# A change to a kernel

A Trainium2 kernel in raw Bass for eight cores. Each change is traced through the code before it is run; then its result is given, and at the end why.

## The inputs

The reference program's inputs, by name, type and shape, before any split over the cores:

~~~text
x: float32 [8, 64, 512]
ctx_1024: float32 [8, 1024, 256]
L0_xattn_Wq: float32 [512, 2048]
L0_xattn_Wk: float32 [256, 2048]
L0_xattn_Wv: float32 [256, 2048]
L0_xattn_Wo: float32 [2048, 512]
L0_xattn_gq: float32 [128]
L0_xattn_gk: float32 [128]
L0_attn_W_in: float32 [512, 512]
L0_attn_W_gate: float32 [2048, 512]
L0_attn_b_gate: float32 [2048]
L0_attn_rms_w: float32 [128]
L0_attn_W_out: float32 [512, 512]
L0_ffn_attn_norm_w: float32 [512]
L0_ffn_q_w: float32 [2048, 512]
L0_ffn_k_w: float32 [512, 512]
L0_ffn_v_w: float32 [512, 512]
L0_ffn_o_w: float32 [512, 2048]
L0_ffn_q_norm_w: float32 [128]
L0_ffn_k_norm_w: float32 [128]
L0_ffn_ffn_norm_w: float32 [512]
L0_ffn_gate_w: float32 [8, 512]
L0_ffn_wg: float32 [8, 352, 512]
L0_ffn_wu: float32 [8, 352, 512]
L0_ffn_wd: float32 [8, 512, 352]
L1_xattn_Wq: float32 [512, 512]
L1_xattn_bq: float32 [512]
L1_xattn_Wk: float32 [256, 512]
L1_xattn_bk: float32 [512]
L1_xattn_Wv: float32 [256, 512]
L1_xattn_bv: float32 [512]
L1_xattn_Wkv_dca: float32 [256, 1024]
L1_xattn_bkv_dca: float32 [1024]
L1_xattn_qn_w: float32 [32]
L1_xattn_qn_b: float32 [32]
L1_xattn_kn_w: float32 [32]
L1_xattn_kn_b: float32 [32]
L1_xattn_kn_dca_w: float32 [32]
L1_xattn_kn_dca_b: float32 [32]
L1_xattn_Wo: float32 [512, 512]
L1_xattn_bo: float32 [512]
L1_attn_wq: float32 [512, 512]
L1_attn_bq: float32 [512]
L1_attn_wk: float32 [512, 512]
L1_attn_bk: float32 [512]
L1_attn_wv: float32 [512, 512]
L1_attn_bv: float32 [512]
L1_attn_wo: float32 [512, 512]
L1_attn_bo: float32 [512]
L1_ffn_ln_w: float32 [512]
L1_ffn_ln_b: float32 [512]
L1_ffn_W1: float32 [2048, 512]
L1_ffn_b1: float32 [2048]
L1_ffn_W2: float32 [512, 2048]
L1_ffn_b2: float32 [512]
~~~

## The kernel

This version passes the check below. Parts that the changes do not touch are left out, as marked.

~~~python
from contextlib import ExitStack
import concourse.bass as bass
import numpy as np
from concourse import mybir
F32 = mybir.dt.float32
F32R = mybir.dt.float32r
BF16 = mybir.dt.bfloat16
I32 = mybir.dt.int32
ALU = mybir.AluOpType
ACT = mybir.ActivationFunctionType
AX = mybir.AxisListType
CORES = 8
P = 128
T, D = 64, 512
FC = D // P
KEYS, C = 1024, 256
KT, CC = KEYS // P, C // P
H = 16
# ... lines 19 to 27 left out
NH = 4
# ... lines 29 to 35 stand in the diff
MXB = 32
ROUNDER = 1.5 * 2.0 ** 23
# ... lines 38 to 44 stand in the diff
    def __init__(self, sem):
# ... lines 46 to 50 left out
class Kit:
    def __init__(self, nc, dram):
        self.nc, self.dram = nc, dram
        self.buf, self.loaded = {}, {}
# ... lines 55 to 65 left out
    def ps(self, name, shape, ctx, dt=F32):
        return ctx.enter_context(self.nc.psum_tensor("ps_" + name, shape, dt))
    def load(self, sp, name, src=None, dst=None, as_name=None):
        key = as_name or name
        self.loaded[key] = self.nc.alloc_semaphore("loaded_" + key)
        sp.dma_start(self.buf[name][:] if dst is None else dst,
                     self.dram[name] if src is None else src).then_inc(self.loaded[key], 16)
    def arrived(self, eng, *names):
        for name in names:
            self.used.add(name)
            eng.wait_ge(self.loaded[name], 16)
def place(k, ctx, buffers):
    nc = k.nc
    base, top = -(-nc.sbuf_base // 64) * 64, nc.sbuf_top
    ctx.enter_context(nc.sbuf_tensor("sb_all", [P, (top - base) // 4 - 16], F32))
# ... lines 81 to 84 left out
        for name, _, _, first, last in sorted(buffers, key=order):
# ... lines 86 to 98 left out
        k.buf[name] = nc.alloc_sbuf_tensor_at("sb_" + name, list(shape), dt, offset=at_of[name])
def memory():
    return [
# ... lines 102 to 125 left out
        ("att0_zmax", [P, 2, 512], F32, B_ATT0, B_ATT0),
# ... lines 127 to 133 stand in the diff
        ("cell_rows", [P, 2, 512], F32, B_CELL, B_CELL),
        ("l0a_xp_rows", [P, DH], F32, B_CELL, B_CELL),
        ("l0a_xp", [P, FC, T], F32, B_CELL, B_CELL),
        ("l0a_gates", [P, 4, NH, T], F32, B_CELL, B_CELL),
# ... lines 138 to 145 stand in the diff
        ("l0f_hidden", [T, D], F32, B_CAUSAL, B_CAUSAL),
        ("l0f_qk", [P, H + G, T], F32, B_CAUSAL, B_CAUSAL),
# ... lines 148 to 158 left out
        ("l0f_route_small", [P, 4], F32, B_EXPERTS, B_EXPERTS),
        ("l0f_before", [P, E, E], F32, B_CAUSAL, B_EXPERTS),
# ... lines 161 to 169 stand in the diff
        ("l1f_w2T", [P, 4 * FC, D], BF16, B_EXPERTS, B_MX),
        ("l1f_ident", [P, P], BF16, B_EXPERTS, B_MX),
# ... lines 172 to 237 left out
def shared_rooms(k):
# ... lines 239 to 250 left out
    spaces = [b[f"wqk_room{i}"][:] for i in range(2)]
    b["l0f_wqk"] = [spaces[f // 2][:, (f % 2) * 2560:(f % 2 + 1) * 2560] for f in range(FC)]
    for i, space in enumerate(spaces):
# ... lines 254 to 269 stand in the diff
    if value > 0:
        eng.wait_ge(sem, value)
def rsqrt(k, dve, y, v, t):
    nv, link = k.nc.vector, k.dve.link
# ... lines 274 to 289 left out
    nv, link = k.nc.vector, k.dve.link
# ... lines 291 to 304 left out
    nv, link = k.nc.vector, k.dve.link
# ... lines 306 to 317 left out
def products(pe, out, pairs):
    for n, (lhsT, rhs) in enumerate(pairs):
        last = pe.matmul(out, lhsT, rhs, start=(n == 0), stop=(n == len(pairs) - 1))
    return last
def split_pairs(a, b):
    return [(a[0], b[0]), (a[0], b[1]), (a[1], b[0])]
def keep_warm(k, pe, bank, n):
    ident = k.buf["ident"][:]
    for _ in range(n):
        pe.matmul(bank[:, 0:2 * P], ident, ident.unsqueeze(1).to_broadcast([P, 2, P]), start=True, stop=True)
def tokens_to_features(k, pe, out, xn):
    for f in range(FC):
        last = pe.transpose(out[:, f * T:(f + 1) * T], xn[:, f * P:(f + 1) * P], k.buf["ident"][0:T, 0:T])
# ... lines 331 to 333 left out
        for half in range(2):
# ... lines 335 to 341 left out
    for half in range(2):
        last = nv.tensor_tensor(x[:, half * DH:(half + 1) * DH], x[:, half * DH:(half + 1) * DH], bank[half * T:(half + 1) * T, 0:DH], ALU.add)
# ... lines 344 to 346 left out
        last = pe.transpose(out[:, i * P:(i + 1) * P], rows[:, i * P:(i + 1) * P], k.buf["ident"][:])
# ... lines 348 to 352 left out
def attend0_block(k):
    nc, b = k.nc, k.buf
    with ExitStack() as ctx:
        ps = k.ps("att0", [P, 8, 512], ctx)
        ps_x, ps_q, ps_qT = ps[:, 4, :], ps[:, 4:6, :], ps[:, 6:8, :]
# ... lines 358 to 360 left out
        S = lambda what: k.sem("att0_" + what)
# ... lines 362 to 367 left out
        scores_done, scaled, maxed, top_turned, top_ready, top_read, spread = (
            S("scores_done"), S("scaled"), S("maxed"), S("top_turned"), S("top_ready"), S("top_read"), S("spread"))
# ... lines 370 to 372 left out
        z, zmax, top, rk = b["att0_z"], b["att0_zmax"], b["att0_top"], b["rk0"]
# ... lines 374 to 379 left out
        def slot(half, t):
            return ps[:, 4 + t % 4, :] if half == 0 else ps[:, t % 2, :]
# ... lines 382 to 388 left out
                def load(*names):
                    for name in names:
                        k.load(sp, name, dst=b[name])
# ... lines 392 to 456 left out
                def spread_max(half):
                    pe.wait_ge(top_ready, half + 1)
                    for i in range(4):
                        last = pe.matmul(ps_max[half][:, i * P:(i + 1) * P], top[:, half, i:i + 1].to_broadcast([P, P]), b["ident"][:], start=True, stop=True)
                    last.then_inc(spread, 1)
# ... lines 462 to 575 left out
                    nv.tensor_tensor(tl[:, q], b["ctxT"][:, q], th[:, q].bitcast(F32), ALU.subtract).then_inc(ctx_split, 1)
# ... lines 577 to 600 left out
                def lower(half, t):
                    if t == 0:
                        dve.wait_ge(spread, half + 1)
                    nv.tensor_tensor(z[:, half, t, :], z[:, half, t, :], ps_max[half], ALU.subtract).then_inc(lowered, 1)
# ... lines 605 to 656 left out
def cell_block(k):
    nc, b = k.nc, k.buf
    with ExitStack() as ctx:
# ... lines 660 to 662 left out
        ps_x = k.ps("l0a_xT", [P, 512], ctx)
        ps_ms = k.ps("l0a_ms", [P, 512], ctx)
        ps_warm = k.ps("cell_warm", [P, 512], ctx)
        S = lambda what: k.sem("cell_" + what)
        values_done, values_stored, values_turned, heads_ready, out_done = (
# ... lines 668 to 674 left out
        with nc.Block() as block:
            @block.sync
            def _(sp):
                for name in ("l1x_wk", "l1x_bk", "l0f_aux", "l0f_gate_w"):
                    k.load(sp, name)
                for i in range(2):
# ... lines 681 to 691 stand in the diff
            @block.tensor
            def _(pe):
                k.arrived(pe, "l0x_wv")
                for n in range(2):
# ... lines 696 to 702 left out
                    last.then_inc(values_done, 1)
                for n in range(2):
                    pe.wait_ge(values_stored, n + 1)
# ... lines 706 to 811 left out
def load_expert(k, sp, e):
    slot = e % SLOTS
    k.load(sp, "l0f_up", k.dram["l0f_up"][e], k.buf[f"l0f_up{slot}"][:], f"up{e}")
    k.load(sp, "l0f_down", k.dram["l0f_down"][e], k.buf[f"l0f_down{slot}"][:], f"down{e}")
def load_part(k, sp, i):
    k.load(sp, "l1f_part", k.dram["l1f_w"][i], k.buf[f"l1f_part{i % PART_SLOTS}"][:], f"part{i}")
def exponents(k, dve, i):
    nv, link = k.nc.vector, k.dve.link
# ... lines 820 to 824 left out
    link(dve, nv.tensor_scalar(top[:].bitcast(I32), top[:].bitcast(I32), 0x7F800000, None, ALU.bitwise_and))
# ... lines 826 to 831 stand in the diff
# ... lines 832 to 838 left out
def round_part(k, act, steps, i):
# ... lines 840 to 842 left out
    k.nc.scalar.activation(raw, raw, ACT.Identity, bias=rounders[:, 0:1]).then_inc(steps.shifted, 1)
    act.wait_ge(steps.shifted, i + 1)
    k.nc.scalar.activation(raw, raw, ACT.Relu, bias=rounders[:, 1:2], scale=-1.0).then_inc(steps.rounded, 1)
def causal_block(k, steps):
# ... lines 847 to 849 left out
    with ExitStack() as ctx:
        ps_q = k.ps("l0f_qk", [P, 3, 512], ctx)
        ps_v = k.ps("l0f_v", [P, 512], ctx)
        ps_r = k.ps("l0f_swapped", [P, 3, 512], ctx)
        ps_x = k.ps("l0f_x", [P, 512], ctx)
        S = lambda what: k.sem("l0f_" + what)
        const_ready, zeroed = S("const_ready"), S("const_zeroed")
        xn_ready, xT_done, xT_ready = S("xn_ready"), S("xT_done"), S("xT_ready")
        qk_done, stored, squared, qk_turned, scaled, v_done, v_ready, rooted = (
# ... lines 859 to 863 left out
# ... lines 864 to 869 stand in the diff
# ... lines 870 to 878 left out
# ... lines 879 to 893 stand in the diff
                swap, mask, before = b["l0f_swap"], b["l0f_mask"], b["l0f_before"]
# ... lines 895 to 898 left out
                ng.memset(before[:], 1.0).then_inc(zeroed, 1)
# ... lines 900 to 917 left out
                for i in range(2):
# ... lines 919 to 932 stand in the diff
                pe.wait_ge(dca_read, 1)
                for n, (first, last) in enumerate(parts):
# ... lines 935 to 937 left out
                for n, (first, last) in enumerate(parts):
                    pe.wait_ge(scaled, n + 1)
                    pe.wait_ge(squared, n + 1)
# ... lines 941 to 947 stand in the diff
# ... lines 948 to 950 left out
# ... lines 951 to 968 stand in the diff
                                     probT[:, 2 * g:2 * g + 2, :].rearrange("p a n -> p (a n)"), start=True, stop=True)
# ... lines 970 to 982 stand in the diff
                    for r in range(first, last):
                        done = activation(squares[:, r], ps_q[:, n, (r - first) * P:(r - first + 1) * P], ACT.Square, accum_out=root[:, 0, r:r + 1])
                    done.then_inc(squared, 1)
                act.wait_ge(v_done, 1)
# ... lines 987 to 1006 stand in the diff
# ... lines 1007 to 1013 left out
                nv.tensor_tensor(b["xT"][:], flat(ps_x), over(w_norm[0], T), ALU.mult).then_inc(xT_ready, 1)
# ... lines 1015 to 1017 left out
                link(dve, nv.tensor_tensor(key[:], ps_r[0:DCA, 2, :], b["l1x_bk_dca"][:], ALU.add))
# ... lines 1019 to 1061 left out
    nv, link = k.nc.vector, k.dve.link
    p, n = x.shape[0], x.shape[1]
    top, inverse = small[0:p, 0, 0:n], small[0:p, 1, 0:n]
    over = lambda v: v.unsqueeze(2).to_broadcast([p, n, MXB])
    link(dve, nv.tensor_reduce(top, x, AX.X, ALU.max, apply_absolute_value=True))
# ... lines 1067 to 1075 left out
def experts_block(k, steps):
    nc, b = k.nc, k.buf
    with ExitStack() as ctx:
        ps_u = k.ps("l0f_up", [P, 2, 512], ctx)
        ps_i = k.ps("l0f_innerT", [P, 512], ctx).rearrange("p (a n) -> p a n", a=2)
        ps_t = k.ps("l1f_scales", [P, 512], ctx)
        ps_d = k.ps("l0f_down", [P, 512], ctx)
        ps_w = k.ps("l1f_wT", [P, 4, 4, P], ctx, BF16)
        ps_l = k.ps("l0f_logits", [P, 512], ctx)
        S = lambda what: k.sem("moe_" + what)
        up_done, tanh_done, gated, inner_ready, inner_turned, innerT_ready, down_done = (
            S("up_done"), S("tanh_done"), S("gated"), S("inner_ready"), S("inner_turned"), S("innerT_ready"), S("down_done"))
# ... lines 1088 to 1094 stand in the diff
        ident16, w1T, w2T = b["l1f_ident"], b["l1f_w1T"], b["l1f_w2T"]
# ... lines 1096 to 1099 left out
        over = lambda v: v.unsqueeze(2).to_broadcast([P, PART // MXB, MXB])
        with nc.Block() as block:
            @block.sync
            def _(sp):
# ... lines 1104 to 1121 stand in the diff
                for i in range(2, PARTS):
# ... lines 1123 to 1127 left out
            def _(pe):
                def up(e):
                    k.arrived(pe, f"up{e}")
                    wait(pe, inner_ready, e - 1)
                    packed(pe, ps_u[:, e % 2, 0:I], b["l0f_h2T"], up_cols(e), FC, (0, I), I).then_inc(up_done, 1)
                def turn_inner(e):
                    pe.wait_ge(inner_ready, e + 1)
                    wait(pe, innerT_ready, e)
# ... lines 1136 to 1138 left out
                def down(e):
# ... lines 1140 to 1145 left out
                    last.then_inc(down_done, 1)
                def turn_part(i):
                    pe.wait_ge(part_done, i + 1)
                    wait(pe, stored, i)
                    for r in range(4):
                        for c in range(4):
                            dst = ps_w[:, c, r, :] if i < 4 else ps_w[:, r, c, :]
                            last = pe.transpose(dst, quant[i % 2][:, (4 * r + c) * P:(4 * r + c + 1) * P], ident16[:])
# ... lines 1154 to 1160 stand in the diff
                k.arrived(pe, "l0f_gate_w")
# ... lines 1162 to 1165 left out
                for e in range(E):
# ... lines 1167 to 1169 left out
                    if e + 2 < E:
                        up(e + 2)
# ... lines 1172 to 1181 stand in the diff
                def store_part(i):
                    act.wait_ge(turned, i + 1)
                    if i < 4:
                        dst, src = w1T[:, :, i * D:(i + 1) * D], ps_w[:].rearrange("p c r n -> p c (r n)")
                    else:
                        dst, src = w2T[:, :, (i - 4) * P:(i - 3) * P], ps_w[:].rearrange("p r c n -> p (r c) n")
                    activation(dst, src, ACT.Identity).then_inc(stored, 1)
                activation(ident16[:], b["ident"][:], ACT.Identity).then_inc(ident_copied, 1)
                def square_keys(t):
                    act.wait_ge(keys_stored, t + 1)
                    wait(act, keys_summed, t)
# ... lines 1193 to 1200 left out
                for e in range(E):
# ... lines 1202 to 1204 left out
                    wait(act, down_done, e - 1)
                    activation(innerT[:, e % 2], ps_i[0:IR, e % 2, 0:2 * P].rearrange("p (j n) -> p j n", j=2), ACT.Identity).then_inc(innerT_ready, 1)
# ... lines 1207 to 1210 left out
                    if e:
# ... lines 1212 to 1221 stand in the diff
                def finish(i):
                    dve.wait_ge(steps.rounded, i + 1)
                    wait(dve, scale_ready, i - 1)
                    wait(dve, turned, i - 1)
# ... lines 1226 to 1251 left out
                def store_keys(t):
                    dve.wait_ge(keys_done, t + 1)
                    nv.tensor_tensor(b["l1x_keys"][:, t, :], ps_l[:], b["l1x_bk"][:], ALU.add).then_inc(keys_stored, 1)
# ... lines 1255 to 1278 left out
                store_keys(KT - 1)
# ... lines 1280 to 1287 stand in the diff
    ss, rk = k.buf["l1x_ss"], k.buf["l1x_rk"]
# ... lines 1289 to 1295 left out
    nv, link = k.nc.vector, k.dve.link
# ... lines 1297 to 1309 left out
def attend1_block(k):
    nc, b = k.nc, k.buf
    with ExitStack() as ctx:
        ps = k.ps("l1x", [P, 8, 512], ctx)
        ps_q, ps_x, ps_dca, ps_d = ps[:, 2, :], ps[:, 3, :], ps[:, 6, :], ps[:, 7, :]
        ps_a, ps_top = ps[:, 0, :], ps[:, 2, :]
        ps_max = [ps[:, 3, :], ps[:, 4, :]]
# ... lines 1317 to 1327 stand in the diff
        dca_scores, dca_shifted, dca_exp, dca_prob, pT_done, pT_ready, d_done, own_ready = (
            S("dca_scores"), S("dca_shifted"), S("dca_exp"), S("dca_prob"), S("dca_pT_done"), S("dca_pT_ready"), S("d_done"), S("own_ready"))
        scores_done, copied, maxed, top_turned, top_read, top_ready, spread = (
            S("scores_done"), S("copied"), S("maxed"), S("top_turned"), S("top_read"), S("top_ready"), S("spread"))
        lowered, exp_done, values_done, added, sums_done = S("lowered"), S("exp_done"), S("values_done"), S("added"), S("sums_done")
        q, a, tmp, small, apart, prob = b["l1x_q"], b["l1x_a"], b["l1x_tmp"], b["l1x_small"], b["l1x_keys_apart"], b["l1x_prob"]
        keys, keyT, values, rows, z, zmax = b["l1x_keys"], b["l1x_keyT"], b["l1x_values"], b["l1x_rows_apart"], b["l1x_z"], b["l1x_zmax"]
# ... lines 1335 to 1342 stand in the diff
        def rows_part(j):
            part = slice(HD1 * j, HD1 * (j + 1))
            return halves_first(rows[part, :, j, :]), turned(ps_a[part])
        def slot(half, i):
            banks = score_banks[half]
            return ps[:, banks[i % len(banks)], :]
        with nc.Block() as block:
# ... lines 1350 to 1354 left out
            def _(pool):
# ... lines 1356 to 1365 left out
                for half, many in enumerate((KT, first_late)):
                    for i in range(1, many):
                        pool.wait_ge(exp_done, half * KT + i + 1)
                        wait(pool, added, half * (KT - 1) + i - 1)
                        first = z[:, half, order[0], :] if i == 1 else total[:, half, :]
# ... lines 1371 to 1380 stand in the diff
                        pe.wait_ge(normed, (t - KT // 2) // 2 + 1)
                    wait(pe, keyT_ready, i - 1)
                    turn(k, pe, ps[:, 4 + i % 2, :], keys[:, t, :], HC).then_inc(keyT_done, 1)
                def scores(half, i):
                    t, n = order[i], half * KT + i
# ... lines 1386 to 1393 stand in the diff
                    last.then_inc(scores_done, 1)
                def turn_max(half):
                    pe.wait_ge(maxed, (half + 1) * (KT - 1))
                    wait(pe, top_read, half)
                    turn(k, pe, ps_top, zmax[:, half, :], 4).then_inc(top_turned, 1)
                def spread_max(half):
                    pe.wait_ge(top_ready, half + 1)
                    for i in range(4):
                        last = pe.matmul(ps_max[half][:, cut(i)], top[:, half, i:i + 1].to_broadcast([P, P]), b["ident"][:], start=True, stop=True)
                    last.then_inc(spread, 1)
                def weigh(half, i):
# ... lines 1405 to 1411 left out
                    if i == KT - 1:
                        last.then_inc(values_done, 1)
# ... lines 1414 to 1420 left out
                tokens_to_features(k, pe, ps_x, b["xn"]).then_inc(xT_done, 1)
# ... lines 1422 to 1452 stand in the diff
                        for side in range(2):
                            last = pe.transpose(ps_dca[:, side * T:(side + 1) * T], prob[:, 8 * side:8 * side + 8, :].rearrange("p h n -> p (h n)"),
                                                b["ident"][0:T, 0:T])
# ... lines 1456 to 1462 stand in the diff
                        last.then_inc(d_done, 1)
# ... lines 1464 to 1468 left out
                for i in range(2, KT):
                    scores(1, i)
# ... lines 1471 to 1483 stand in the diff
                add_up(1, total[:, 1, :], False, True)
# ... lines 1485 to 1493 stand in the diff
                def copy_scores(half, i):
                    act.wait_ge(scores_done, half * KT + i + 1)
                    bias = mask[:, 0:1] if order[i] == 0 else 0.0
                    activation(z[:, half, order[i], :], slot(half, i), ACT.Identity, bias=bias).then_inc(copied, 1)
                def exponentials(half, i):
                    act.wait_ge(lowered, half * KT + i + 1)
# ... lines 1500 to 1509 stand in the diff
                    last = activation(*rows_part(j), ACT.Identity)
# ... lines 1511 to 1523 stand in the diff
                    if i == 5:
                        act.wait_ge(pT_done, 1)
                        activation(b["l1x_dca_pT"][:], ps_dca[:, 0:2 * T].rearrange("p (a n) -> p a n", a=2), ACT.Identity).then_inc(pT_ready, 1)
# ... lines 1527 to 1535 left out
            def _(dve):
# ... lines 1537 to 1540 left out
                def highest(half, i):
# ... lines 1542 to 1548 stand in the diff
                    dve.wait_ge(top_ready, half + 1)
                    dve.sem_inc(top_read, 1)
                def lower(half, i):
                    if i == 0:
                        dve.wait_ge(spread, half + 1)
                    nv.tensor_tensor(z[:, half, order[i], :], z[:, half, order[i], :], ps_max[half], ALU.subtract).then_inc(lowered, 1)
                def join(half):
                    dve.wait_ge(values_done, half + 1)
# ... lines 1557 to 1566 left out
                link(dve, nv.tensor_tensor(q[:], ps_q[:, 0:DH], b["l1x_bq"][:], ALU.add))
# ... lines 1568 to 1579 left out
                nv.tensor_tensor(by_head(b["l1x_dca_values"][:]), by_head(ps_dca), b["l1x_own"][:].unsqueeze(2).to_broadcast([P, H, HD1]),
                                 ALU.mult).then_inc(dv_ready, 1)
# ... lines 1582 to 1593 left out
                        nv.tensor_tensor(prob[:], prob[:], over(small[0:T, 3, :]), ALU.mult).then_inc(dca_prob, 1)
# ... lines 1595 to 1606 stand in the diff
                join(0)
                join(1)
def linear_block(k):
    nc, b = k.nc, k.buf
    VW = P + 4
    with ExitStack() as ctx:
        ps_o = k.ps("lin_o", [P, 512], ctx)
        ps_v = k.ps("lin_v", [P, 512], ctx)
        ps_d = k.ps("lin_d", [P, 512], ctx)
        ps_q = k.ps("lin_q", [P, 512], ctx)
        ps_x = k.ps("lin_x", [P, 512], ctx)
        ps_k = k.ps("lin_k", [P, 512], ctx)
        ps_kv = k.ps("lin_kv", [P, 2, 512], ctx)
        S = lambda what: k.sem("lin_" + what)
        out_done = S("out_done")
        xn_ready, xT_done, xT_ready = S("xn_ready"), S("xT_done"), S("xT_ready")
        k_done, v_done, q_done, k_biased, k_low, k_exp, keys_ready = S("k_done"), S("v_done"), S("q_done"), S("k_biased"), S("k_low"), S("k_exp"), S("keys_ready")
# ... lines 1624 to 1626 left out
        heads, keys, keys_exp, values, kv, rows = b["l1x_heads"], b["l1a_keys"], b["l1a_keys_exp"], b["l1a_values"], b["l1a_kv"], b["l1a_rows"]
# ... lines 1628 to 1727 left out
def mx_block(k):
    nc, b = k.nc, k.buf
    with ExitStack() as ctx:
# ... lines 1731 to 1735 left out
        S = lambda what: k.sem("l1f_" + what)
# ... lines 1737 to 1923 left out
    dram = {name: nc.dram_tensor("in_" + name, a.shape, mybir.dt.from_np(a.dtype), kind="ExternalInput").ap()
            for name, a in {**shared, **own[0]}.items()}
# ... lines 1926 to 1930 left out
~~~

## The check

Each version is built for the chip and then run in the instruction-level simulator with its race detector on. The run must end, and the outputs must be finite and agree with the reference within bounds. A version can fail by a data race, a semaphore race, a deadlock, NaN or inf, wrong values, a read of memory that it has not written, or a refusal by the build. The simulator fills memory that was never written with NaN and refuses most reads of bytes that still belong to an earlier tile.

## Change 1, to the kernel above

~~~diff
--- before.py
+++ after.py
@@ -29,7 +29,7 @@
 E, I = 8, 352
 IH = I // 2
 IC, IR = 4, I // 4
-SLOTS, EARLY = 5, 3
+SLOTS, EARLY = 4, 2
 DH = D // 2
 LOWEST = -3.0e38
 THIRD_ORDER = 3.0 / 8.0
@@ -38,7 +38,6 @@
 PARTS, PART = 8, 4 * D
 PART_SLOTS = 3
 HF = 4 * D // 2
-EARLY_VALUES = 2
 HC = H // 4
 (B_ATT0, B_CELL, B_CAUSAL, B_EXPERTS, B_ATT1, B_LINEAR, B_MX) = range(7)
 class Steps:
@@ -127,7 +126,7 @@
         ("att0_top", [P, 2, 4], F32, B_ATT0, B_ATT0),
         ("l0x_share", [P, PAIRS], F32, B_ATT0, B_CELL),
         ("means0", [P, CC, H, T], F32, B_ATT0, B_CELL),
-        ("ctxT1", [P, CC, KEYS], F32, B_EXPERTS, B_ATT1),
+        ("ctxT1", [P, CC, KEYS], F32, B_CELL, B_EXPERTS),
         ("l0x_heads", [P, H, T], F32, B_CELL, B_CELL),
         ("l0a_b_gate", [P, 4 * NH], F32, B_ATT0, B_CELL),
         ("l0a_rms_w", [P, 1], F32, B_ATT0, B_CELL),
@@ -138,8 +137,12 @@
         ("l0a_cell", [P, NH, T], F32, B_CELL, B_CELL),
         ("l0a_square", [P, NH, T], F32, B_CELL, B_CELL),
         ("l0a_ms", [T, 3, NH], F32, B_CELL, B_CELL),
-        ("wqk_room0", [P, 5120], F32, B_CELL, B_ATT1),
-        ("wqk_room1", [P, 5120], F32, B_CELL, B_ATT1),
+        ("wqk_room0", [P, 5120], F32, B_CELL, B_EXPERTS),
+        ("wqk_room1", [P, 5120], F32, B_CELL, B_EXPERTS),
+        ("l1x_values", [P, KT, D], F32, B_CAUSAL, B_ATT1),
+        ("l1x_wv", [P, CC, D], F32, B_CELL, B_CAUSAL),
+        ("l1x_ss", [P, KT, H], F32, B_EXPERTS, B_ATT1),
+        ("l1x_rk", [P, KT, H], F32, B_EXPERTS, B_ATT1),
         ("l0f_wv_room", [P, 2048], F32, B_CELL, B_EXPERTS),
         ("l0f_aux", [P, 2 * FC + 2 + 2 * T], F32, B_CELL, B_CAUSAL),
         ("l0f_gate_w", [P, FC, E], F32, B_CELL, B_EXPERTS),
@@ -161,9 +164,9 @@
         ("l0f_shares", [P, E], F32, B_EXPERTS, B_EXPERTS),
         ("l0f_inner", [P, 2, IH], F32, B_EXPERTS, B_EXPERTS),
         ("l0f_innerT", [IR, 2, 2, P], F32, B_EXPERTS, B_EXPERTS),
-    ] + [(f"l0f_up{i}", [P, FC, 2 * I], F32, B_CAUSAL if i else B_CELL, B_EXPERTS) for i in range(EARLY)
-    ] + [(f"l1f_part{i}", [P, PART], F32, B_CAUSAL, B_EXPERTS) for i in range(2)
-    ] + [(f"l0f_down{i}", [IR, IC, D], F32, B_CAUSAL if i else B_CELL, B_EXPERTS) for i in range(EARLY)
+    ] + [(f"up_room{i}", [P, FC * 2 * I], F32, B_CAUSAL, B_ATT1) for i in range(EARLY)
+    ] + [(f"l1f_part{i}", [P, PART], F32, B_EXPERTS if i else B_CAUSAL, B_EXPERTS) for i in (0, 2)
+    ] + [(f"l0f_down{i}", [IR, IC, D], F32, B_CAUSAL, B_EXPERTS) for i in range(EARLY)
     ] + [(f"l1f_part_q{i}", [P, PART], BF16, B_EXPERTS, B_EXPERTS) for i in range(2)
     ] + [(f"l1f_{what}{i}", [P, PART // MXB], F32, B_CAUSAL, B_EXPERTS) for i in range(2) for what in ("part_top", "part_inverse")] + [
         ("l1f_w1T", [P, FC, 4 * D], BF16, B_EXPERTS, B_MX),
@@ -254,16 +257,17 @@
         b[f"l0f_up{EARLY + i}"] = space[:, 0:2816].rearrange("p (f n) -> p f n", f=FC)
         b[f"l0f_down{EARLY + i}"] = space[0:IR, 2816:4864].rearrange("p (c n) -> p c n", c=IC)
     b["l0f_wv"] = b["l0f_wv_room"][:].rearrange("p (f n) -> p f n", f=FC)
-    b["l1f_part2"] = b["l0f_wv_room"][:]
-    b["l1x_wq"] = spaces[0][:, 0:2048].rearrange("p (f n) -> p f n", f=FC)
-    b["l1x_wv"], b["l1x_wdv"] = [spaces[0][:, i * 1024:(i + 1) * 1024].rearrange("p (c n) -> p c n", c=CC) for i in (2, 3)]
-    b["l1x_ss"], b["l1x_rk"] = [spaces[0][:, 4864 + i * KT * H:4864 + (i + 1) * KT * H].rearrange("p (t h) -> p t h", h=H) for i in range(2)]
-    b["l1x_values"] = spaces[1][:, 0:KT * D].rearrange("p (t n) -> p t n", n=D)
+    b["l1f_part1"] = b["l0f_wv_room"][:]
+    ups = [b[f"up_room{i}"][:] for i in range(EARLY)]
+    for i, up in enumerate(ups):
+        b[f"l0f_up{i}"] = up.rearrange("p (f n) -> p f n", f=FC)
+    b["l1x_wq"] = ups[0][:, 0:2048].rearrange("p (f n) -> p f n", f=FC)
+    b["l1x_bq"] = ups[0][:, 2048:2048 + DH]
+    b["l1x_ctx_rep"] = ups[0][:, 2304:2560].rearrange("p (c h n) -> p c h n", c=CC, h=8)
+    b["l1x_wdv"] = ups[1][:, 0:1024].rearrange("p (c n) -> p c n", c=CC)
     b["l0f_above"] = spaces[1][:, 4864:4992].rearrange("p (a e n) -> p a e n", a=2, e=E)
     b["l1x_rk_early"] = spaces[1][:, 4992:5120].rearrange("p (t h) -> p t h", h=H)
     b["l1x_rk_late"] = b["l1x_tmp"][:, 0:KT * H].rearrange("p (t h) -> p t h", h=H)
-    b["l1x_bq"] = spaces[0][:, 4096:4096 + DH]
-    b["l1x_ctx_rep"] = spaces[0][:, 4352:4608].rearrange("p (c h n) -> p c h n", c=CC, h=8)
     b["l0x_wkT"] = b["l0x_fold_room"][:].rearrange("p (h n) -> p h n", h=H)
     b["l0a_w_in"], b["l0a_w_out"] = [b["l0x_fold_room"][:, i * 2048:(i + 1) * 2048].rearrange("p (f n) -> p f n", f=FC) for i in range(2)]
 def wait(eng, sem, value):
@@ -681,11 +685,13 @@
                     k.load(sp, "l0f_wqk", k.dram["l0f_wqk"][:, 2 * i:2 * i + 2, :],
                            b[f"wqk_room{i}"][:].rearrange("p (f n) -> p f n", f=2), f"l0f_wqk{i}")
                 k.load(sp, "l0f_wv", dst=b["l0f_wv"])
-                for name in ("l1x_ctx_dca", "l1x_wdk", "l1x_bk_dca", "l1x_norm_vecs"):
+                for name in ("l1x_ctx_dca", "l1x_wdk", "l1x_wv"):
+                    k.load(sp, name)
+                k.load(sp, "ctxT1", k.dram["ctxT"])
+                for name in ("l1x_bk_dca", "l1x_norm_vecs"):
                     k.load(sp, name)
                 sp.wait_ge(out_done, 1)
                 k.load(sp, "l0f_wo", dst=b["l0f_wo"])
-                load_expert(k, sp, 0)
             @block.gpsimd
             def _(pool):
                 k.clear_spent()
@@ -826,6 +832,8 @@
     return nv.tensor_scalar(inverse[:].bitcast(I32), top[:].bitcast(I32), -1.0, float(260 << 23), ALU.mult, ALU.add)
 def block_scale(k, i, out):
     return k.nc.vector.tensor_scalar(out, k.buf[f"l1f_part_top{i % 2}"][:], -2.0 ** -6, None, ALU.mult)
+def value_rows(k, pe, out, t):
+    return products(pe, out, [(k.buf["ctxT1"][:, c, t * P:(t + 1) * P], k.buf["l1x_wv"][:, c, :]) for c in range(CC)])
 class PartSteps:
     def __init__(self, k):
         self.rounders_ready, self.exps_ready, self.scaled, self.shifted, self.rounded = (
@@ -864,6 +872,8 @@
         dca_done, dca_read, dca_ready, dca_turned, apart_zeroed = (
             S("dca_done"), S("dca_read"), S("dca_ready"), S("dca_turned"), S("apart_zeroed"))
         dca_split = S("dca_split")
+        values_done, values_stored = S("l1x_values_done"), S("l1x_values_stored")
+        value_banks = [ps_v[:], ps_q[:, 2, :], ps_v[:], ps_v[:], ps_v[:], ps_q[:, 0, :], ps_q[:, 0, :], ps_q[:, 1, :]]
         key, apart = b["l1x_key"], b["l1x_keys_apart"]
         kd_w, kd_b = [b["l1x_norm_vecs"][0:DCA, i, :].unsqueeze(1).to_broadcast([DCA, H, HD1]) for i in (3, 4)]
         aux, root, prob, small = b["l0f_aux"], b["l0f_root"], b["l0f_prob"], b["l0f_small"]
@@ -879,15 +889,15 @@
         with nc.Block() as block:
             @block.sync
             def _(sp):
-                for e in range(1, EARLY):
+                load_part(k, sp, 0)
+                for e in range(EARLY):
                     load_expert(k, sp, e)
-                for i in range(2):
-                    load_part(k, sp, i)
                 sp.wait_ge(qk_done, 3)
-                for e in range(EARLY, SLOTS):
+                load_expert(k, sp, EARLY)
+                sp.wait_ge(v_done, 1)
+                load_part(k, sp, 1)
+                for e in range(EARLY + 1, SLOTS):
                     load_expert(k, sp, e)
-                sp.wait_ge(v_done, 1)
-                load_part(k, sp, 2)
             @block.gpsimd
             def _(pool):
                 ng = nc.gpsimd
@@ -919,14 +929,20 @@
                     scale_part(k, pool, steps, i)
             @block.tensor
             def _(pe):
+                def values(t):
+                    value_rows(k, pe, value_banks[t], t).then_inc(values_done, 1)
                 k.arrived(pe, "l1x_wdk", "l1x_ctx_dca")
                 products(pe, ps_r[0:DCA, 2, :], [(b["l1x_ctx_dca"][:, c, :], b["l1x_wdk"][:, c, :]) for c in range(CC)]).then_inc(dca_done, 1)
-                keep_warm(k, pe, ps_v, 6)
+                k.arrived(pe, "l1x_wv", "ctxT1")
+                values(0)
+                values(1)
                 pe.wait_ge(xn_ready, 1)
                 tokens_to_features(k, pe, ps_x, b["xn"]).then_inc(xT_done, 1)
                 k.arrived(pe, "l0f_wqk0", "l0f_wqk1", "l0f_wv")
                 pe.wait_ge(xT_ready, 1)
                 for n, (first, last) in enumerate(parts):
+                    if n == 2:
+                        pe.wait_ge(values_stored, 2)
                     packed(pe, ps_q[:, n, 0:(last - first) * P], b["xT"], b["l0f_wqk"], FC, (first * P, (R + first) * P), (last - first) * P
                            ).then_inc(qk_done, 1)
                 output_rows(pe, ps_v, b["xT"], b["l0f_wv"], FC).then_inc(v_done, 1)
@@ -941,7 +957,7 @@
                     pe.matmul(ps_q[:, n, 0:(last - first) * P], b["l0f_swap"][:], qk[:, 2 * first:2 * last, :].rearrange("p a n -> p (a n)"),
                               start=True, stop=True).then_inc(swapped, 1)
                 pe.wait_ge(v_ready, 1)
-                keep_warm(k, pe, ps_v, 3)
+                values(2)
                 pe.wait_ge(rooted, 1)
                 for n in range(G // 2):
                     last = pe.matmul(ps_x[:, n * P:(n + 1) * P], root[:, 1, PAIRS + n:PAIRS + n + 1].to_broadcast([P, P]), b["ident"][:],
@@ -951,18 +967,22 @@
                 for hc in range(HC):
                     last = pe.transpose(ps_r[:, 2, 256 + hc * DCA:256 + (hc + 1) * DCA], key[:, hc * P:(hc + 1) * P], b["ident"][0:DCA, 0:DCA])
                 last.then_inc(dca_turned, 1)
-                keep_warm(k, pe, ps_v, 5)
+                pe.wait_ge(values_stored, 3)
+                values(3)
                 pe.wait_ge(keys_ready, 1)
                 for r in range(PAIRS):
                     last = pe.matmul(ps_r[:, 0, r * T:(r + 1) * T], qk_cos[:, 2 * r:2 * r + 2, :].rearrange("p a n -> p (a n)"),
                                      b["l0f_keyT"][:, r * G // PAIRS, :], start=True, stop=True)
                 last.then_inc(scores_done, 1)
-                keep_warm(k, pe, ps_v, 10)
+                pe.wait_ge(values_stored, 4)
+                values(4)
+                values(5)
+                keep_warm(k, pe, ps_q[:, 1, :], 1)
                 pe.wait_ge(prob_done, 1)
                 for r in range(PAIRS):
                     last = pe.transpose(ps_r[0:T, 1 + r // 4, (r % 4) * P:(r % 4 + 1) * P], prob[:, r, :], b["ident"][:])
                 last.then_inc(probT_done, 1)
-                keep_warm(k, pe, ps_v, 2)
+                keep_warm(k, pe, ps_x, 2)
                 pe.wait_ge(probT_ready, 1)
                 for g in range(G):
                     last = pe.matmul(ps_q[:, 1 + g // 2, (g % 2) * 256:(g % 2 + 1) * 256], b["l0f_v"][:, g * HD0:(g + 1) * HD0],
@@ -970,13 +990,21 @@
                 last.then_inc(heads_done, 1)
                 k.arrived(pe, "l0f_wo")
                 pe.wait_ge(heads_ready, 1)
+                pe.wait_ge(values_stored, 6)
                 output_rows(pe, ps_v, attended, b["l0f_wo"], H).then_inc(out_done, 1)
-                keep_warm(k, pe, ps_q[:, 0, :], 9)
+                values(6)
+                values(7)
+                keep_warm(k, pe, ps_q[:, 2, :], 1)
                 pe.wait_ge(xn_ready, 2)
                 tokens_to_features(k, pe, ps_x, b["xn"]).then_inc(xT_done, 1)
             @block.scalar
             def _(act):
                 activation = nc.scalar.activation
+                def store_values(t):
+                    act.wait_ge(values_done, t + 1)
+                    activation(b["l1x_values"][:, t, :], value_banks[t], ACT.Identity).then_inc(values_stored, 1)
+                store_values(0)
+                store_values(1)
                 for n, (first, last) in enumerate(parts):
                     act.wait_ge(qk_done, n + 1)
                     activation(rows[:, n, 0:(last - first) * P], ps_q[:, n, 0:(last - first) * P], ACT.Identity).then_inc(stored, 1)
@@ -987,20 +1015,26 @@
                 for half in range(2):
                     last = activation(b["l0f_v"][:, half * DH:(half + 1) * DH], ps_v[half * T:(half + 1) * T, 0:DH], ACT.Identity)
                 last.then_inc(v_ready, 1)
+                store_values(2)
                 act.wait_ge(apart_zeroed, 1)
                 act.wait_ge(dca_turned, 1)
                 for j in range(4):
                     part = slice(HD1 * j, HD1 * (j + 1))
                     last = activation(apart[part, :, j, :], ps_r[part, 2, 256:256 + HC * DCA].rearrange("p (c n) -> p c n", c=HC), ACT.Identity)
                 last.then_inc(dca_split, 1)
+                store_values(3)
                 act.wait_ge(shifted, 1)
                 activation(prob[:], prob[:], ACT.Exp).then_inc(exp_done, 1)
+                store_values(4)
+                store_values(5)
                 act.wait_ge(probT_done, 1)
                 activation(probT, ps_r[0:T, 1:3, :].rearrange("p a (r m) -> p (a r) m", m=P), ACT.Identity).then_inc(probT_ready, 1)
                 act.wait_ge(heads_done, 1)
                 activation(attended, ps_q[:, 1:3, :].rearrange("p a (h n) -> p (a h) n", n=T), ACT.Identity).then_inc(heads_ready, 1)
                 for i in range(2):
                     round_part(k, act, steps, i)
+                store_values(6)
+                store_values(7)
             @block.vector
             def _(dve):
                 nv, link = nc.vector, k.dve.link
@@ -1088,7 +1122,6 @@
         ident_copied, part_done, turned, stored = S("ident_copied"), S("part_done"), S("part_turned"), S("part_stored")
         logits_done, route_shifted, route_exp = S("logits_done"), S("route_shifted"), S("route_exp")
         scale_ready = S("part_scale_ready")
-        early_v_done, early_v_stored = S("l1x_early_v_done"), S("l1x_early_v_stored")
         keys_done, keys_stored, keys_squared, keys_summed, rk_ready, keys_normed = (
             S("l1x_" + what) for what in ("keys_done", "keys_stored", "keys_squared", "keys_summed", "rk_ready", "keys_normed"))
         inner, innerT = b["l0f_inner"], b["l0f_innerT"]
@@ -1104,18 +1137,19 @@
                 def part(i):
                     wait(sp, part_done, i - PART_SLOTS + 1)
                     load_part(k, sp, i)
-                k.load(sp, "ctxT1", k.dram["ctxT"])
+                load_part(k, sp, 2)
                 for e in range(SLOTS, E):
                     part(e - SLOTS + PART_SLOTS)
                     sp.wait_ge(down_done, e - SLOTS + 1)
                     load_expert(k, sp, e)
-                part(PARTS - 2)
                 part(PARTS - 1)
                 for name in ("l1x_own", "l1x_v_biases"):
                     k.load(sp, name)
-                sp.wait_ge(down_done, EARLY + 1)
-                for name in ("l1x_ctx_rep", "l1x_wdv", "l1x_wv", "l1x_wq", "l1x_bq"):
+                sp.wait_ge(down_done, SLOTS + 1)
+                for name in ("l1x_wq", "l1x_bq", "l1x_ctx_rep"):
                     k.load(sp, name, dst=b[name])
+                sp.wait_ge(down_done, SLOTS + 2)
+                k.load(sp, "l1x_wdv", dst=b["l1x_wdv"])
             @block.gpsimd
             def _(pool):
                 k.clear_spent()
@@ -1154,7 +1188,6 @@
                     last.then_inc(turned, 1)
                 def keys(t):
                     if t == 0:
-                        k.arrived(pe, "ctxT1")
                         pe.wait_ge(route_shifted, 1)
                     wait(pe, keys_stored, t)
                     products(pe, ps_l[:], [(b["ctxT1"][:, c, t * P:(t + 1) * P], b["l1x_wk"][:, c, :]) for c in range(CC)]).then_inc(keys_done, 1)
@@ -1172,10 +1205,8 @@
                     down(e)
                     keys(e)
                 turn_part(PARTS - 1)
-                k.arrived(pe, "l1x_wv")
                 pe.wait_ge(inner_ready, E)
-                for t in range(EARLY_VALUES):
-                    value_rows(k, pe, ps_u[:, t, :], t).then_inc(early_v_done, 1)
+                keep_warm(k, pe, ps_u[:, 0, :], 8)
             @block.scalar
             def _(act):
                 activation = nc.scalar.activation
@@ -1212,10 +1243,6 @@
                         square_keys(e - 1)
                 square_keys(KT - 1)
                 store_part(PARTS - 1)
-                act.wait_ge(down_done, SLOTS)
-                for t in range(EARLY_VALUES):
-                    act.wait_ge(early_v_done, t + 1)
-                    activation(b["l1x_values"][:, t, :], ps_u[:, t, :], ACT.Identity).then_inc(early_v_stored, 1)
             @block.vector
             def _(dve):
                 nv, link = nc.vector, k.dve.link
@@ -1280,8 +1307,6 @@
                 dve.wait_ge(down_done, E)
                 link(dve, add_rows(nv, b["x"], ps_d))
                 link(dve, layer_norm(k, dve, b["x"][:], b["xn"][:]))
-def value_rows(k, pe, out, t):
-    return products(pe, out, [(k.buf["ctxT1"][:, c, t * P:(t + 1) * P], k.buf["l1x_wv"][:, c, :]) for c in range(CC)])
 def sum_squares(k, t):
     return k.nc.vector.tensor_reduce(k.buf["l1x_ss"][:, t, :], k.buf["l1x_squares"][:].rearrange("p (h d) -> p h d", d=HD1), AX.X, ALU.add)
 def key_scales(k, dve, tiles, scratch):
@@ -1317,11 +1342,10 @@
         out_banks = [ps[:, 6:8, :], ps[:, 0:2, :]]
         sum_cols = [ps[:, 6:8, T:2 * T], ps[:, 2:4, 0:T]]
         score_banks = [[0, 1], [0, 1, 5]]
-        value_banks = [0, 1, 7, 7, 7, 7]
         mask = b["l1x_mask"]
         S = lambda what: k.sem("l1x_" + what)
         zeroed, xT_done, xT_ready = S("zeroed"), S("xT_done"), S("xT_ready")
-        dv_done, dv_ready, v_done, v_stored = S("dv_done"), S("dv_ready"), S("v_done"), S("v_stored")
+        dv_done, dv_ready = S("dv_done"), S("dv_ready")
         rk_ready, normed, keyT_done, keyT_ready = S("late_rk_ready"), S("normed"), S("keyT_done"), S("keyT_ready")
         q_done, q_ready, a_ready, qT_done, qT_ready, aT_done, rows_ready = (
             S("q_done"), S("q_ready"), S("a_ready"), S("qT_done"), S("qT_ready"), S("aT_done"), S("rows_ready"))
@@ -1335,8 +1359,9 @@
         top, total, share = b["l1x_top"], b["l1x_zmax"], b["l1x_share"]
         own, heads = b["l1x_own_heads"], b["l1x_heads"]
         qn_w, qn_b, kn_w = [b["l1x_norm_vecs"][:, i, :].unsqueeze(1).to_broadcast([P, PAIRS, HD1]) for i in range(3)]
-        order = list(range(1, KT)) + [0]
-        first_late = KT // 2
+        order = [1, 2, 3, 0] + list(range(KT // 2, KT))
+        first_late = 2
+        ahead = 4
         cut = lambda t: slice(t * P, (t + 1) * P)
         in_heads = lambda v: v.rearrange("p (c j n) -> p c j n", c=2, j=4)
         turned = lambda bank: bank[:, 0:DH].rearrange("p (j a t) -> p j a t", j=2, a=2)
@@ -1371,10 +1396,6 @@
                         ng.tensor_tensor(total[:, half, :], first, z[:, half, order[i], :], ALU.add).then_inc(added, 1)
             @block.tensor
             def _(pe):
-                def values_of(n):
-                    if n > 2:
-                        pe.wait_ge(v_stored, n)
-                    value_rows(k, pe, ps[:, value_banks[n], :], EARLY_VALUES + n).then_inc(v_done, 1)
                 def turn_keys(i):
                     t = order[i]
                     if t >= KT // 2:
@@ -1386,8 +1407,10 @@
                     if half == 0:
                         pe.wait_ge(keyT_ready, i + 1)
                         wait(pe, copied, i - 1)
+                        wait(pe, maxed, i - 2)
                     else:
                         wait(pe, copied, KT - 1 + i if i < 2 else KT + i - 2)
+                        wait(pe, maxed, KT - 2 + i if i < 2 else KT + i - 4)
                     for c in range(2):
                         last = pe.matmul(slot(half, i)[:, c * 256:(c + 1) * 256], keyT[:, 2 * half + c, cut(t)],
                                          rows[:, 2 * half + c].rearrange("p j n -> p (j n)"), start=True, stop=True)
@@ -1422,31 +1445,25 @@
                 k.arrived(pe, "l1x_wq")
                 pe.wait_ge(xT_ready, 1)
                 output_rows(pe, ps_q, b["xT"], b["l1x_wq"], FC).then_inc(q_done, 1)
-                for n in range(2):
-                    values_of(n)
-                turn_keys(0)
-                turn_keys(1)
+                for i in range(ahead):
+                    turn_keys(i)
                 k.arrived(pe, "l1x_ctx_rep", "l1x_wdv")
                 products(pe, ps_dca, [(b["l1x_ctx_rep"][:, c].rearrange("p h n -> p (h n)"), b["l1x_wdv"][:, c, :]) for c in range(CC)]).then_inc(dv_done, 1)
-                pe.wait_ge(v_stored, 1)
+                keep_warm(k, pe, ps_d, 2)
                 pe.wait_ge(a_ready, 1)
                 turn(k, pe, ps_a, a, 2).then_inc(aT_done, 1)
                 turn(k, pe, ps_x, q, 2).then_inc(qT_done, 1)
-                values_of(2)
                 pe.wait_ge(rows_ready, 2)
-                pe.wait_ge(v_stored, 2)
                 for i in range(KT):
                     scores(0, i)
-                    if i + 2 < KT:
-                        turn_keys(i + 2)
+                    if i + ahead < KT:
+                        turn_keys(i + ahead)
                     if i == 0:
                         pe.wait_ge(qT_ready, 1)
                         for hc in range(HC):
                             last = pe.matmul(ps_q[0:T, hc * 4 * DCA:(hc + 1) * 4 * DCA], b["l1x_qT"][:, hc, :], apart[:, hc].rearrange("p a n -> p (a n)"),
                                              start=True, stop=True)
                         last.then_inc(dca_scores, 1)
-                    if i < 3:
-                        values_of(3 + i)
                     if i == 4:
                         pe.wait_ge(dv_ready, 1)
                         pe.wait_ge(dca_prob, 1)
@@ -1456,7 +1473,6 @@
                         last.then_inc(pT_done, 1)
                     if i == 6:
                         pe.wait_ge(pT_ready, 1)
-                        pe.wait_ge(v_stored, KT - EARLY_VALUES)
                         for hc in range(HC):
                             last = pe.matmul(ps_d[:, hc * T:(hc + 1) * T], b["l1x_dca_values"][:, hc * P:(hc + 1) * P], b["l1x_dca_pT"][:, hc // 2, :],
                                              start=True, stop=True)
@@ -1471,13 +1487,13 @@
                     weigh(0, i - 2)
                 turn_max(1)
                 weigh(0, KT - 2)
+                spread_max(1)
                 weigh(0, KT - 1)
-                spread_max(1)
                 for i in range(KT):
                     weigh(1, i)
                     if i >= first_late:
                         add_up(1, z[:, 1, order[i], :], i == first_late, False)
-                    if i == 5:
+                    if i == 2:
                         pe.wait_ge(added, KT - 1)
                         add_up(0, total[:, 0, :], True, True)
                 pe.wait_ge(added, KT - 1 + first_late - 1)
@@ -1485,9 +1501,6 @@
             @block.scalar
             def _(act):
                 activation = nc.scalar.activation
-                def store_values(n):
-                    act.wait_ge(v_done, n + 1)
-                    activation(values[:, EARLY_VALUES + n, :], ps[:, value_banks[n], :], ACT.Identity).then_inc(v_stored, 1)
                 def store_keys(i):
                     act.wait_ge(keyT_done, i + 1)
                     activation(keyT[:, :, cut(order[i])], ps[:, 4 + i % 2, :].rearrange("p (c n) -> p c n", c=HC), ACT.Identity).then_inc(keyT_ready, 1)
@@ -1500,10 +1513,8 @@
                     activation(z[:, half, order[i], :], z[:, half, order[i], :], ACT.Exp, scale=HD1 ** -0.5).then_inc(exp_done, 1)
                 act.wait_ge(xT_done, 1)
                 activation(b["xT"][:], flat(ps_x), ACT.Identity).then_inc(xT_ready, 1)
-                for n in range(2):
-                    store_values(n)
-                store_keys(0)
-                store_keys(1)
+                for i in range(ahead):
+                    store_keys(i)
                 act.wait_ge(zeroed, 3)
                 act.wait_ge(aT_done, 1)
                 for j in range(2):
@@ -1511,13 +1522,10 @@
                 last.then_inc(rows_ready, 1)
                 act.wait_ge(qT_done, 1)
                 activation(halves_first(b["l1x_qT"][:]), turned(ps_x), ACT.Identity).then_inc(qT_ready, 1)
-                store_values(2)
                 for i in range(KT):
                     copy_scores(0, i)
-                    if i + 2 < KT:
-                        store_keys(i + 2)
-                    if i < 3:
-                        store_values(3 + i)
+                    if i + ahead < KT:
+                        store_keys(i + ahead)
                     if i == 2:
                         act.wait_ge(dca_shifted, 1)
                         activation(prob[:], prob[:], ACT.Exp, scale=HD1 ** -0.5).then_inc(dca_exp, 1)
@@ -1542,7 +1550,8 @@
                     dve.wait_ge(copied, half * KT + i + 1)
                     wait(dve, maxed, half * (KT - 1) + i - 1)
                     before = z[:, half, order[0], :] if i == 1 else zmax[:, half, :]
-                    nv.tensor_tensor(zmax[:, half, :], z[:, half, order[i], :], before, ALU.max).then_inc(maxed, 1)
+                    fresh = slot(half, i) if order[i] else z[:, half, 0, :]
+                    nv.tensor_tensor(zmax[:, half, :], fresh, before, ALU.max).then_inc(maxed, 1)
                 def read_top(half):
                     dve.wait_ge(top_turned, half + 1)
                     nv.tensor_reduce(top[:, half, :], ps_top.rearrange("p (i n) -> p i n", i=4), AX.X, ALU.max).then_inc(top_ready, 1)
@@ -1595,12 +1604,12 @@
                 dve.wait_ge(d_done, 1)
                 nv.tensor_tensor(own[:], flat(ps_d), biases[:, 0, :].unsqueeze(2).to_broadcast([P, FC, T]), ALU.add).then_inc(own_ready, 1)
                 read_top(0)
-                highest(1, 1)
-                for i in range(2, KT):
-                    lower(0, i - 2)
+                lower(0, 0)
+                lower(0, 1)
+                for i in range(1, KT):
                     highest(1, i)
-                lower(0, KT - 2)
-                lower(0, KT - 1)
+                    if i + 1 < KT:
+                        lower(0, i + 1)
                 read_top(1)
                 for i in range(KT):
                     lower(1, i)
~~~

### Trace

1. Inventory, in diff order.
 - Constants: `SLOTS, EARLY = 4, 2`; `EARLY_VALUES` goes.
 - Memory: `ctxT1` now spans CELL to EXPERTS and the wqk rooms end at EXPERTS. `l1x_values`, `l1x_wv`, `l1x_ss`, `l1x_rk` and `up_room0/1` are buffers, and `l1f_part0/2` are tensors.
 - Rooms: part1 aliases `l0f_wv_room`; wq, bq, ctx_rep and wdv move into `up_room`.
 - Cell: loads `l1x_wv` and `ctxT1`; expert 0 moves out.
 - Causal: reordered loads; eight value tiles in `ps_v` and `ps_q` banks, with `values_done` and `values_stored`.
 - Experts: load loop and late loads change; early values give way to `keep_warm`.
 - Attend1: value work goes; new `order`, `first_late = 2`, `ahead = 4`; `highest` reads PSUM; new `maxed` waits; reordered lowers, `spread_max(1)` and `add_up(0)`.

2. Room sizes. `up_room` has 4*704 = 2816 floats. wq takes 0:2048, bq 2048:2304, ctx_rep 2304:2560, all inside. wdv takes 0:1024 of room 1. Experts 2 and 3 use `l0f_up{EARLY + i}` in the wqk rooms, so slots 0 to 3 all have names. Part slots 0, 1, 2 are also all named.

3. Space, per partition, for the printed changes. Causal gains values 16384, ctxT1 8192 and wv 4096, and loses up2 11264, down2 8192 and one part 8192: +1024 bytes. Experts gains values 16384 and ss/rk 1024, and loses 19456: −2048. Attend1 frees two rooms of 20480 plus ctxT1, and gains 16384 + 22528 + 1024. The full list is left out, so fit cannot be totalled; nothing printed shows an excess.

4. Who writes `ctxT1` and `l1x_wv` before the first read? Cell issues both loads; causal's PE runs `k.arrived(pe, "l1x_wv", "ctxT1")` before `values(0)`. The experts block drops its ctxT1 wait, but the same engine already took it in causal. Attend1's printed value calls are gone, so the end at EXPERTS fits.

5. Causal value banks, by tile: v, q2, v, v, v, q0, q0, q1.
 - Tiles 0 and 1 precede everything in those banks. The third qk part writes q2 after `values_stored` 2, which also covers the v output in `ps_v`.
 - Tile 2 follows `v_ready`, after ACT read both halves. Tile 3 waits stored 3, tile 4 stored 4.
 - Tile 5 writes q0, which held swapped rows. Does DVE still read them? PE has passed `keys_ready`, and scores take `qk_cos`. The reader lines are left out, but those operands depend on the swapped products, so the reads precede.
 - The out rows need stored 6, covering tile 4. Tile 6 in q0 is covered too (tile 5). Tile 7 in q1 follows `heads_ready`, after ACT read the heads.
 - `keep_warm` on `ps_x` comes after scores; the norm factors there feed the keys, so the same `keys_ready` covers it as far as the printed lines show.

6. Can causal deadlock? ACT starts with stores 0 and 1, which need only DMAs and PE's first products. PE at n=2 waits for those. PE's wait for stored 3 needs ACT's store 2, issued before ACT's `dca_turned` wait, and PE has already incremented `dca_turned`. Stored 4 follows ACT's split, before its `shifted` wait. Stored 6 is needed only after `heads_ready`, later in ACT's order. Stores 6 and 7 sit after `round_part`; no PE wait in this block depends on them. No cycle.

7. Causal loads. Expert 2 goes into a wqk room after `qk_done` 3. Part 1 lands in the wv room after `v_done` 1, whose matmuls read it. Part 2 is first loaded in experts; causal rounds only `range(2)`.

8. Experts loads, e = 4..7: part 3..6, then the expert. Part i waits part_done i−2, so slot i%3 is free. Expert e waits `down_done` e−3, so down(e−4) is complete, and up(e−4) with it.
 - Does PE block? `up(4)` in trip 2 needs part_done 1 and down_done 1; `up(7)` in trip 5 needs part_done 4 and down_done 4. Downs 0..3 are earlier trips. The finish calls need only parts loaded earlier in SP's order. The exact place of `turn_part` is left out, yet nothing printed makes part_done 4 depend on up(7).
 - wq waits down_done 5: room 0's last expert is 4. wdv waits 6: room 1's last is 5. Closed.
 - `keep_warm` on `ps_u` bank 0 follows `inner_ready` E.

9. Attend1 start. Removed waits `v_stored` 1 and 2 guarded values in banks 0 and 1, which no longer occur there. `turn_keys(0..3)` uses banks 4, 5, 4, 5 with keyT_ready 1 and 2 for the reuse; ACT stores four. Tiles 1, 2, 3, 0 need no `normed`. `scores(0,0)` reuses ps_a's bank 0 after `rows_ready` 2.

10. Does `turn_keys(4)`, now before the DCA scores, hang on `normed` 1? The producers are left out. The printed DVE order has dv_ready before the score loop; no printed line makes normed depend on `dca_scores`. Pool's setting of the mask for ACT's tile 0, now trip 3, is also left out.

11. `highest` reads `slot(half, i)` after the copy, one PSUM and one SBUF input, legal for VectorE. The Trainium skill's PSUM page says two engines on one bank and quadrant collide, reads included; ACT's copy is over by `copied`. Against PE, half 0: scores(0,i) reuses trip i−2's bank with copied i−1 and maxed i−2, exactly highest(0,i−2). Half 1: i=0 has maxed 6 (trip 6, bank 0); i=1 has 7 (trip 7); i=2 uses bank 5, no earlier maximum; i=3 has 7, trip 0 having none; i=4 has 8, highest(1,1); i=7 has 11, highest(1,4), same bank 1. Tile 0 takes the masked z. All match.

12. Cycle in the second half? DVE: lower(0,0), lower(0,1), highest(1,1), lower(0,2), and so on to highest(1,7). lower(0,j) now follows highest(1,j−1), where before it followed highest(1,j+1): a weaker demand on ACT's copies. scores(1,4) needs highest(1,1), whose score came three trips earlier. `spread_max(1)` needs read_top(1), which follows every lower of half 0; weigh(0,7) is not needed for it.

13. Sums. Half 1: Pool adds trips 0 and 1; PE adds i = 2..7; the final wait is 7+1 = 8, met. `add_up(0)` at i=2 waits 7, all half-0 adds; its start clears bits in banks 6 and 7 after all half-0 weighing. Half 1's sums use banks 2 and 3, whose last readers precede its exponentials. weigh(1) overwrites banks 0 and 1 only after exponentials that follow all maxima.

14. Weighing: the riskiest new access is VectorE's read of score banks, closed by `wait(pe, maxed, KT - 2 + i if i < 2 else KT + i - 4)` and its half-0 twin. What remains is unseen: allocator fit, `normed`, Pool's setting of the mask. The forecast is a pass.

Verdict before the run: it passes the check (chance of passing: 77 in 100).

### Result

The version passed the check. It also gave the right result on a Trainium2 chip.

## Why change 1 passed

A near version failed with a data race:

~~~text
RaceCondition: Single-core race (core 0)
WRITE(sb_wqk_room0_88) without proper synchronization with prior op WRITE(sb_wqk_room0_88) that updates loaded_down6 to 16, but this WRITE only waited on loaded_down6 >= 0 since its last clear or decrement (16 increments before that are not counted). Both are SDMA packets (numbered per (queue, engine) ring, over the whole run, in the order their producers registered them): prior is packets on HWDGE queue of SP (qSPDynamicHW) engines 0,1,2,3,4,5,6,7,8,9,10 (#53 on engine 0); current is packets on HWDGE queue of SP (qSPDynamicHW) engines 0,1,2,3,4,5,6,7,8,9,10,11,12,13,14,15 (#61 on engine 0): t [cut]
[cut]
~~~

From that version to this one:

~~~diff
--- before.py
+++ after.py
@@ -269,6 +269,4 @@
     b["l1x_rk_early"] = spaces[1][:, 4992:5120].rearrange("p (t h) -> p t h", h=H)
     b["l1x_rk_late"] = b["l1x_tmp"][:, 0:KT * H].rearrange("p (t h) -> p t h", h=H)
-    b["l1x_bq"] = spaces[0][:, 4096:4096 + DH]
-    b["l1x_ctx_rep"] = spaces[0][:, 4352:4608].rearrange("p (c h n) -> p c h n", c=CC, h=8)
     b["l0x_wkT"] = b["l0x_fold_room"][:].rearrange("p (h n) -> p h n", h=H)
     b["l0a_w_in"], b["l0a_w_out"] = [b["l0x_fold_room"][:, i * 2048:(i + 1) * 2048].rearrange("p (f n) -> p f n", f=FC) for i in range(2)]
~~~

The easiest place to break was the late load of `l1x_bq` and `l1x_ctx_rep`, which SP issues after `down_done` 5 (`SLOTS + 1`), so only experts 0 to 4 are known to be finished. It is sound because both names now lie in `up_room0`: slot 0 holds experts 0 and 4, and the views take columns 2048:2304 and 2304:2560.

The near version kept the two old assignments after the new ones. A later assignment to a key wins, so both names pointed into `wqk_room0` again, at 4096:4352 and 4352:4608. That room is now slot 2, for experts 2 and 6, and its `down` view is 2816:4864.

The message names the earlier write by `loaded_down6` in `sb_wqk_room0`. Its engines 0 to 10 fit 88 partitions (11 is the largest divisor up to 16), and the later write uses 16. That later write is one of the two loads, since no other load that SP issues after `down6` in this block goes to that room; the message cuts off before a name. `down_done` 5 counts downs 0 to 4 and does not cover the load of `down6`.

The rule, from the message and the Trainium skill's page "DMA: Bandwidth & Descriptors": issue order on one queue does not order two writes; a wait on the first one's completion does.

In the old kernel these lines were safe: with `EARLY` 3 and `SLOTS` 5, room 0 was slot 3, holding only expert 3, and `EARLY + 1` = 4 covered it.

The trace in hindsight. Steps 2 and 8 decided it: the views fit `up_room`, and `down_done` 5 and 6 cover experts 4 and 5, the last in slots 0 and 1. Neither remarked that the old assignments of `l1x_bq` and `l1x_ctx_rep` had to go; step 1 only lists the move. The byte sums in step 3, the `maxed` counts in step 11 and the final 8 in step 13 recount correctly.

Steps 3, 5, 8, 10 and 13 rested partly on left-out lines: the full buffer list, DVE's reads of the swapped rows, the place of `turn_part`, the producer of `normed` and Pool's setting of the mask, and `weigh`. The pass settles allocator fit and those waits for this program in the simulator; the chip's right result is a separate observation.

To carry over. When buffer views move to another room and slot counts change, check that no later assignment restores the old view, and that the wait before each load covers the last expert held in the room the name finally points to.
